# A change to a kernel

A Trainium2 kernel in raw Bass for eight cores. Each change is traced through the code before it is run; then its result is given, and at the end why.

## The inputs

From the reference program:

~~~python
kernel_name = 'mk_decoder_preln_d2_seqx_r4_fc1d6d'
~~~

The reference program's inputs, by name, type and shape, before any split over the cores:

~~~text
x: float32 [4, 512, 512]
ctx_1024: float32 [4, 512, 256]
L0_attn_weight_qkv: float32 [768, 512]
L0_attn_weight_proj: float32 [512, 512]
L0_xattn_Wq: float32 [128, 256]
L0_xattn_bq: float32 [128]
L0_xattn_Wk: float32 [128, 256]
L0_xattn_bk: float32 [128]
L0_ffn_w_gate: float32 [512, 2048]
L0_ffn_w_up: float32 [512, 2048]
L0_ffn_w_down: float32 [2048, 512]
L1_attn_Wq_down: float32 [384, 512]
L1_attn_q_ln_g: float32 [384]
L1_attn_q_ln_b: float32 [384]
L1_attn_Wq_up: float32 [3072, 384]
L1_attn_bq_up: float32 [3072]
L1_attn_Wkv_down: float32 [192, 512]
L1_attn_kv_ln_g: float32 [128]
L1_attn_kv_ln_b: float32 [128]
L1_attn_Wkv_up: float32 [4096, 128]
L1_attn_bkv_up: float32 [4096]
L1_attn_Wo: float32 [512, 2048]
L1_xattn_in_proj_w: float32 [512, 256]
L1_xattn_conv_w: float32 [512, 1, 4]
L1_xattn_conv_b: float32 [512]
L1_xattn_x_proj_w: float32 [48, 512]
L1_xattn_dt_proj_w: float32 [512, 16]
L1_xattn_dt_proj_b: float32 [512]
L1_xattn_A_log: float32 [512, 16]
L1_xattn_D: float32 [512]
L1_ffn_w1: float32 [1408, 512]
L1_ffn_w2: float32 [1408, 512]
L1_ffn_w3: float32 [512, 1408]
~~~

## The kernel

This version passes the check below. Parts that the changes do not touch are left out, as marked.

~~~python
from contextlib import ExitStack
import concourse.bass as bass
from concourse import mybir
F32 = mybir.dt.float32
F32R = mybir.dt.float32r
BF16 = mybir.dt.bfloat16
ALU = mybir.AluOpType
ACT = mybir.ActivationFunctionType
AX_X = mybir.AxisListType.X
NCORES = 8
P = 128
NB = 4
NT = 512
NP = NT // P
HALF = NT // 2
NOWN = HALF // P
D = 512
KD = D // P
# ... lines 19 to 26 left out
CT = DI // P
# ... lines 28 to 33 left out
H1, DN, DR, DV, QL, KVL = 16, 128, 64, 128, 384, 128
QK = QL + KVL + DR
KQ = QL // P
PAIRS = H1 // 2
# ... lines 38 to 40 left out
W1_CHUNKS = {"q": KQ, "kv": 1, "o": 2}
# ... lines 42 to 46 left out
NCHUNK, CH = 3 * CHUNKS, KD * FF1 // CHUNKS
# ... lines 48 to 56 left out
    def sb(name, shape, dt=F32):
        return ctx.enter_context(nc.sbuf_tensor(name, shape, dt))
# ... lines 59 to 65 left out
def mm3(pe, out, a, b, start=True, stop=True):
    pe.matmul(out, a[0], b[0], start=start, stop=False)
    pe.matmul(out, a[0], b[1], start=False, stop=False)
    return pe.matmul(out, a[1], b[0], start=False, stop=stop)
def lo_part(engine, out, full, hi):
    return engine.tensor_tensor(out, full, hi.bitcast(F32), ALU.subtract)
# ... lines 72 to 87 left out
        last = dve.bn_stats(f.stats[:, b, :], front_tile(g, b, p))
# ... lines 89 to 91 left out
        last = dve.bn_aggr(f.mv[:, b, :], f.stats[:, b, :])
# ... lines 93 to 98 left out
def stage_context(nc, g):
    with ExitStack() as ctx:
        sb, ps, sems = tensors(nc, ctx)
# ... lines 102 to 136 left out
        with nc.Block() as block:
            @block.sync
            def _(sp):
# ... lines 140 to 161 left out
            def _(act):
# ... lines 163 to 207 left out
            def _(pool):
# ... lines 209 to 217 left out
            def _(dve):
# ... lines 219 to 283 left out
            def _(pe):
# ... lines 285 to 302 left out
                for ct in range(CT):
                    pe.wait_ge(s["u_lo"], ct + 1)
                    done = mm3(pe, pa[2][0:48], xproj(ct), [us[:, h, ct] for h in range(2)], ct == 0, ct == CT - 1)
# ... lines 306 to 319 left out
def stage_front(nc, g):
    with ExitStack() as ctx:
        sb, ps, sems = tensors(nc, ctx)
# ... lines 323 to 333 left out
        kv = sb("att0_kv", [P, 2, NB, 2 * KV0 * DH0])
        att = sb("att0_att", [P, D])
        at = sb("att0_at", [P, 2, KD, P], F32R)
# ... lines 337 to 365 left out
        with nc.Block() as block:
            @block.sync
            def _(sp):
# ... lines 369 to 371 left out
                for q in range(NCHUNK):
                    weight, cols = chunk(q)
# ... lines 374 to 380 left out
            def _(act):
# ... lines 382 to 393 left out
                order = iter(range(NCHUNK))
# ... lines 395 to 479 left out
            def _(pool):
# ... lines 481 to 515 left out
            def _(dve):
# ... lines 517 to 555 left out
                def weighted(p):
                    dve.wait_ge(s["probs"], p + 1)
                    if p:
                        dve.wait_ge(s["att"], p)
                    for b in range(NB):
                        pr = probs[:, :, b:b + 1].rearrange("p (g r) o -> p g r o", g=KV0).to_broadcast([P, KV0, R0, DH0])
                        dve.tensor_tensor(heads(pv[:, b]), grouped(kv[:, p % 2, b, VO:]), pr, ALU.mult).then_inc(s["pv"], 1)
                def mlp_lo(t):
                    dve.wait_ge(fs["hi"], t + 1)
                    cols = slice(t * P, (t + 1) * P)
# ... lines 566 to 568 left out
                for p in range(NP + 3):
                    queries, end, cross, mlp = parts(p)
                    more = p + 1 < NP
# ... lines 572 to 603 left out
                        dve.tensor_tensor(g.X[:, p - 2], g.X[:, p - 2], op[:], ALU.add).then_inc(cs["x_add"], 1)
# ... lines 605 to 616 left out
                        dve.tensor_tensor(g.X[:, p - 1], g.X[:, p - 1], op[:], ALU.add).then_inc(s["x_add"], 1)
            @block.tensor
            def _(pe):
# ... lines 620 to 626 left out
                def turn1(n, t):
                    z = (cs, fs)[n]
                    bank = mlp_bank(t) if n else xp[1]
# ... lines 630 to 692 left out
def stage_ffn0(nc, g):
    with ExitStack() as ctx:
        sb, ps, sems = tensors(nc, ctx)
# ... lines 696 to 699 left out
        RING = 3
# ... lines 701 to 728 left out
        with nc.Block() as block:
            @block.sync
            def _(sp):
# ... lines 732 to 734 left out
                def load_chunk(q):
                    weight, cols = chunk(q)
# ... lines 737 to 739 left out
                def store_chunk(q):
                    weight, cols = chunk(q)
# ... lines 742 to 763 left out
            def _(pool):
# ... lines 765 to 770 left out
                    pool.tensor_tensor(dt, dt, g.soft_ln[:, ct], ALU.add).then_inc(s["sum"], 1)
# ... lines 772 to 790 left out
            def _(act):
# ... lines 792 to 802 left out
                def h_abs(v):
                    c, cols = unit(v)
# ... lines 805 to 808 left out
                def h_hi(v):
                    c, cols = unit(v)
# ... lines 811 to 841 left out
            def _(dve):
# ... lines 843 to 845 left out
                def compare(v):
                    _, cols = unit(v)
# ... lines 848 to 854 left out
                def rank_a(v):
                    _, cols = unit(v)
# ... lines 857 to 861 left out
                def rank_b(v):
                    _, cols = unit(v)
# ... lines 864 to 867 left out
                def select(v):
                    c, cols = unit(v)
# ... lines 870 to 874 left out
                def h_lo(v):
                    c, cols = unit(v)
# ... lines 877 to 936 left out
                    dve.tensor_tensor(g.X[:, t], g.X[:, t], op[t][:], ALU.add).then_inc(s["x_add"], 1)
# ... lines 938 to 945 left out
            def _(pe):
# ... lines 947 to 961 left out
                for c in range(C0):
                    x = lambda k: [xt[:, y, k] for y in range(2)]
                    for j in range(M):
# ... lines 965 to 969 left out
                        for which, bank in enumerate((gp, up)):
                            for k in range(KD):
                                at = (which * KD + k) * P
                                done = mm3(pe, bank[j % 2][:], [wgu[:, n % RING, y, at:at + P] for y in range(2)], x(k),
# ... lines 974 to 980 left out
def latent_down(nc, g, s):
    with ExitStack() as ctx:
        def sb(name, shape, dt=F32):
            return ctx.enter_context(nc.sbuf_tensor(name, shape, dt))
# ... lines 985 to 998 left out
        gb = sb("down_gb", [P, 2 * KQ + 2])
# ... lines 1000 to 1007 left out
        cols = lambda t: slice(t * P, (t + 1) * P)
# ... lines 1009 to 1012 left out
        with nc.Block() as block:
            @block.sync
            def _(sp):
# ... lines 1016 to 1023 left out
            def _(act):
# ... lines 1025 to 1051 left out
                def scale(c, half, out, done):
                    act.wait_ge(s["t_ps"], NCH * half + c + 1)
                    act.activation(out, turned_latent(c, half), ACT.Identity, bias=offset[c], scale=gain[c]).then_inc(done, 1)
                act.wait_ge(s["gb"], 1)
# ... lines 1056 to 1059 left out
                act.copy(g.kr[:], up[NCH][:]).then_inc(s["kr_hi"], 1)
                act.copy(g.kr_below[DR:], up[NCH][DR:]).then_inc(s["kr_hi"], 1)
                for c in range(KQ):
                    act.wait_ge(s["t_mul1"], c + 1)
                    act.copy(latent(c, 0, 1), scaled[:, 1, c]).then_inc(s["t_hi1"], 1)
# ... lines 1065 to 1068 left out
            def _(pool):
                for k in range(KD // 2, KD):
                    pool.wait_ge(s["w_hi"], k + 1)
                    lo_part(pool, wpart(1, k), wraw[:, k * QK:(k + 1) * QK], wpart(0, k)).then_inc(s["w_lo_b"], 1)
# ... lines 1073 to 1076 left out
                for c in range(NCH):
                    pool.wait_ge(s["t_mul0"], c + 1)
                    pool.wait_ge(s["t_hi0"], c + 1)
                    lo_part(pool, latent(c, 1, 0), scaled[:, 0, c], latent(c, 0, 0)).then_inc(s["t_lo"], 1)
                pair_lo(pool, g, "kv", 0, 0)
            @block.vector
            def _(dve):
                def x_lo(t):
                    dve.wait_ge(s["hi"], t + 1)
                    lo_part(dve, xt[:, 1, :, cols(t)], turned(t), xt[:, 0, :, cols(t)]).then_inc(s["lo"], 1)
                def key(t):
                    a, half = down[:, t, QL + KVL:], DR // 2
                    dve.tensor_tensor(kr[:, t, 0], a, table[:, 0, t], ALU.mult).then_inc(s["kr"], 1)
                    dve.tensor_tensor(kr2[:, t, 0:half], a[:, half:], table[:, 1, t, 0:half], ALU.mult).then_inc(s["kr"], 1)
                    dve.tensor_tensor(kr2[:, t, half:], a[:, 0:half], table[:, 1, t, half:], ALU.mult).then_inc(s["kr"], 1)
                    dve.wait_ge(s["kr"], 5 * t + 3)
                    dve.tensor_tensor(kr[:, t, 0], kr[:, t, 0], kr2[:, t], ALU.add).then_inc(s["kr"], 1)
                    dve.wait_ge(s["kr"], 5 * t + 4)
                    dve.tensor_copy(kr[:, t, 1], kr[:, t, 0]).then_inc(s["kr"], 1)
                for k in range(KD // 2):
                    dve.wait_ge(s["w_hi"], k + 1)
                    lo_part(dve, wpart(1, k), wraw[:, k * QK:(k + 1) * QK], wpart(0, k)).then_inc(s["w_lo_a"], 1)
                dve.wait_ge(s["load"], 32)
                dve.tensor_scalar(gb[:, 0:2 * KQ], gb[:, 0:2 * KQ], SCALE1, None, ALU.mult).then_inc(s["gb"], 1)
# ... lines 1101 to 1104 left out
                dve.tensor_scalar(g.bias[:, :, 0:3], g.bias[:, :, 0:3], SCALE1, None, ALU.mult).then_inc(g.s["consts"], 1)
                for t in range(NP):
# ... lines 1107 to 1117 left out
                    for n, part in enumerate(parts):
                        k = 2 * t + n
                        dve.tensor_scalar(part, part, mv[:, k, 0:1], rstd[:, k:k + 1], ALU.subtract, ALU.mult).then_inc(s["norm2"], 1)
                def multiply(c):
                    dve.wait_ge(s["t_ps"], NCH + c + 1)
                    dve.tensor_scalar(scaled[:, 1, c], turned_latent(c, 1), gain[c], offset[c], ALU.mult, ALU.add).then_inc(s["t_mul1"], 1)
                def low(c):
# ... lines 1125 to 1129 left out
                    lo_part(dve, latent(c, 1, 1), scaled[:, 1, c], latent(c, 0, 1)).then_inc(s["t_lo"], 1)
                dve.wait_ge(s["gb"], 1)
# ... lines 1132 to 1135 left out
                lo_part(dve, g.kr[below], up[NCH][below], g.kr[below]).then_inc(s["kr_lo"], 1)
# ... lines 1137 to 1143 left out
            def _(pe):
# ... lines 1145 to 1178 left out
def pair_load(sp, g, piece, r):
    at, size = W1_PIECES[piece]
    if r:
        sp.wait_ge(g.s[f"{piece}_lo"], W1_CHUNKS[piece] * r)
    sp.dma_start(g.raw[piece][:], g.dram["pair_w"][r, :, at:at + size]).then_inc(g.s[f"{piece}_load"], 16)
def pair_chunk(g, piece, r, h, k):
    at, size = W1_PIECES[piece]
    n = size // W1_CHUNKS[piece]
    return g.pair_w[:, r % 2, h, at + k * n:at + (k + 1) * n], g.raw[piece][:, k * n:(k + 1) * n]
def pair_hi(act, g, piece, r, k):
    out, raw = pair_chunk(g, piece, r, 0, k)
    act.wait_ge(g.s[f"{piece}_load"], 16 * (r + 1))
    act.copy(out, raw).then_inc(g.s[f"{piece}_hi"], 1)
def pair_lo(pool, g, piece, r, k):
    out, raw = pair_chunk(g, piece, r, 1, k)
    pool.wait_ge(g.s[f"{piece}_hi"], W1_CHUNKS[piece] * r + k + 1)
    lo_part(pool, out, raw, pair_chunk(g, piece, r, 0, k)[0]).then_inc(g.s[f"{piece}_lo"], 1)
def latent_heads(nc, g, s):
    with ExitStack() as ctx:
        def sb(name, shape, dt=F32):
            return ctx.enter_context(nc.sbuf_tensor(name, shape, dt))
        def ps(name, shape, dt=F32):
            return ctx.enter_context(nc.psum_tensor(name, shape, dt))
        U = 2
        rope, a_all = g.rope, g.a_all
        qn = sb("pair_qn", [P, 2, 2, NT], F32R)
        kn = sb("pair_kn", [P, 2, 2, NT], F32R)
        qr, swapped, rot = (sb(f"pair_{n}", [P, NT]) for n in ("qr", "qr_swapped", "rot"))
        qr_hi = sb("pair_qr_hi", [P, NT], F32R)
        qr1 = sb("pair_qr1", [P, 2, U, NT], F32R)
        qr2 = sb("pair_qr2", [P, 2, NT], F32R)
        v = sb("pair_v", [P, 2, NP, 2 * DV], F32R)
        pr_ = sb("pair_probs", [P, NP, NT])
        pt = sb("pair_pt", [P, 2, NP, NT], F32R)
        ot = sb("pair_ot", [P, 2, 2, NT], F32R)
        nmax, psum_, prec = (sb(f"pair_{n}", [P, NP]) for n in ("nmax", "psum", "prec"))
        loaded = sb("silu_loaded", [P, 1])
        NROW = 2
        rows_b, rows_c = sb("scan_rows_b", [P, NROW, NT]), sb("scan_rows_c", [P, NROW, HALF])
        da = sb("scan_da", [P, 2, NT])
        st = sb("scan_state", [P, 3, NT])
        sc = [ps(f"pair_s{k}", [P, NT]) for k in range(2)]
        tb = [ps(f"pair_t{k}", [P, NT]) for k in range(2)]
        gb = [ps(f"pair_g{k}", [P, NT]) for k in range(2)]
        ob = [ps(f"pair_o{k}", [P, NT]) for k in range(2)]
# ... lines 1224 to 1250 stand in the diff
            return bias(r, {"qn": 0, "kn": 3}[kind] + u)
        def W(r, h, at, n):
            return g.pair_w[:, r % 2, h, at:at + n]
        with nc.Block() as block:
            @block.sync
            def _(sp):
                def load_rows(n):
# ... lines 1258 to 1261 left out
                    sp.dma_start(rows_c[:, n % NROW], g.bc_dram[NS + n:NS + n + 1, HALF:].to_broadcast([P, HALF])).then_inc(rows_load[n % NROW], 16)
                def rotary(r):
                    half = DR // 2
                    sp.wait_ge(s["qr_in"], r + 1)
                    if r:
                        sp.wait_ge(s["rot"], r)
                    for k in range(2 * U):
                        sp.dma_start(swapped[k * half:(k + 1) * half], qr[(k ^ 1) * half:((k ^ 1) + 1) * half]).then_inc(s["qr_swap"], 16)
                    sp.wait_ge(s["qr_hi"], r + 1)
                    if r >= 2:
                        sp.wait_ge(s["s_ps"], U * NP * (r - 1))
                    for u in range(U):
                        for k in range(2):
                            sp.dma_start(qr1[k * DR:(k + 1) * DR, r % 2, u].bitcast(F32),
                                         qr_hi[u * DR:(u + 1) * DR].bitcast(F32)).then_inc(s["qr_dup"], 16)
                load_rows(0)
                for piece in ("q", "kv"):
                    pair_load(sp, g, piece, 1)
                rotary(0)
# ... lines 1281 to 1292 left out
            def _(pool):
# ... lines 1294 to 1301 left out
                def gate_rstd(tok):
                    rstd_of(pool, g, s, tok + 1, g.gate_mv[:, tok, 1:2], g.gate_rstd[:, tok:tok + 1])
                for piece in ("q", "kv"):
                    for k in range(W1_CHUNKS[piece]):
                        pair_lo(pool, g, piece, 1, k)
                dbu(0)
                for m in range(NSTEP):
                    n, ct = m // CT, m % CT
                    r = m // (U * CT)
# ... lines 1311 to 1315 left out
                    own = st[:, m % 3, HALF:]
# ... lines 1317 to 1319 left out
                    pool.tensor_tensor(g.y[:, ct], g.y[:, ct], own, ALU.add).then_inc(s["y"], 1)
                    at = m % (U * CT)
                    if r + 2 < PAIRS and at in split_at:
                        pair_lo(pool, g, split_at[at][0], r + 2, split_at[at][1])
                    if at < W1_CHUNKS["o"]:
                        pair_lo(pool, g, "o", r, at)
# ... lines 1326 to 1328 left out
            def _(act):
                def rotary(r):
                    act.wait_ge(s["rot"], r + 1)
                    if r:
# ... lines 1333 to 1352 stand in the diff
                    act.activation(da[:, n % 2], g.dt[:, n % CT], ACT.Exp, scale=a_all[:, n % CT, n // CT:n // CT + 1]).then_inc(s["da"], 1)
                def exp(n, q):
                    act.wait_ge(s["nmax"], n + 1)
                    act.activation(pr_[:, q], sc[q % 2][:], ACT.Exp, bias=nmax[:, q:q + 1],
                                   accum_out=psum_[:, q:q + 1]).then_inc(s["exp"], 1)
# ... lines 1358 to 1375 stand in the diff
                    more_pairs = r + 1 < PAIRS
                    for u in range(U):
                        more = more_pairs or u < U - 1
                        for q in range(NP):
                            n = NP * (U * r + u) + q
                            act.wait_ge(s["t_ps2"], n + 1)
                            act.copy(pt[:, 0, :, q * P:(q + 1) * P], tb[q % 2][:].rearrange("p (k q) -> p k q", k=NP)).then_inc(s["pt_hi"], 1)
                            if u and more and q:
                                exp(n + NP - 1, q - 1)
                            if more:
                                decay(n)
                            if u == 0 and q:
                                if q >= 2:
# ... lines 1389 to 1401 stand in the diff
                                    act.wait_ge(s["w_ps"], NP * r)
                                pair_hi(act, g, "o", r + 1, at - (U * NP - W1_CHUNKS["o"]))
                        if more:
                            exp(NP * (U * r + u + 2) - 1, NP - 1)
                        else:
                            for n in range(CT * NS - CT, CT * NS):
                                decay(n)
# ... lines 1409 to 1419 stand in the diff
                def rotate_a(r):
                    dve.wait_ge(s["qr_in"], r + 1)
                    if r:
                        dve.wait_ge(s["qr_hi"], r)
                        dve.wait_ge(s["qr_lo"], r)
                    dve.tensor_tensor(rot[:], qr[:], rope[:, 0], ALU.mult).then_inc(s["rot1"], 1)
                def rotate_b(r):
# ... lines 1427 to 1429 left out
                    dve.wait_ge(s["rot2"], r + 1)
                    dve.tensor_tensor(rot[:], rot[:], swapped[:], ALU.add).then_inc(s["rot"], 1)
                def rotate_lo(r):
                    dve.wait_ge(s["qr_hi"], r + 1)
# ... lines 1434 to 1451 stand in the diff
                def normalise(n, u, q):
                    dve.wait_ge(s["exp"], n + 1)
                    dve.reciprocal(prec[:, q:q + 1], psum_[:, q:q + 1]).then_inc(s["prec"], 1)
                    if u == 0:
                        dve.wait_ge(s["prec"], n + 1)
                        dve.tensor_scalar(pr_[:, q], pr_[:, q], prec[:, q:q + 1], None, ALU.mult).then_inc(norm_sem[0], 1)
                def add(r, tok, out):
                    dve.wait_ge(s["w_ps"], NP * r + tok + 1)
                    if r:
                        dve.wait_ge(s["x_add"], NP * r)
                    dve.tensor_tensor(g.X[:, tok], g.X[:, tok], out[:], ALU.add).then_inc(s["x_add"], 1)
                def scan(n):
                    dve.wait_ge(s["da"], n + 1)
# ... lines 1465 to 1475 stand in the diff
                    if q:
                        normalise(q - 1, 0, q - 1)
                normalise(NP - 1, 0, NP - 1)
                for r in range(PAIRS):
                    more_pairs = r + 1 < PAIRS
                    for u in range(U):
                        more = more_pairs or u < U - 1
                        for q in range(NP):
                            n = NP * (U * r + u) + q
                            dve.wait_ge(s["pt_hi"], n + 1)
                            lo_part(dve, pt[:, 1, :, q * P:(q + 1) * P], tb[q % 2][:].rearrange("p (k q) -> p k q", k=NP),
# ... lines 1487 to 1517 stand in the diff
                    add(PAIRS - 1, tok, last_bank[tok])
                    dve.wait_ge(s["x_add"], NP * (PAIRS - 1) + tok + 1)
                    dve.bn_stats(g.gate_stats[:, tok, :], g.X[:, tok]).then_inc(s["stats"], 1)
                    dve.wait_ge(s["stats"], tok + 1)
# ... lines 1522 to 1543 stand in the diff
                        last = mm3(pe, out[:], [W(r, h, KVO + u * DN, DN) for h in range(2)], [g.ckv[:, h] for h in range(2)])
                    else:
                        at = {"qn": u, "qr": 2}[kind] * P
                        for k in range(KQ):
                            last = mm3(pe, out[:], [W(r, h, k * 3 * P + at, P) for h in range(2)],
                                       [g.cq[:, h, k] for h in range(2)], k == 0, k == KQ - 1)
# ... lines 1550 to 1556 stand in the diff
                    if n >= 2:
                        pe.wait_ge(s["exp"], n - 1)
                    cols = slice(q * P, (q + 1) * P)
                    mm3(pe, sc[q % 2][:], [qn[:, u, h, cols] for h in range(2)], [kn[:, u, h] for h in range(2)], True, False)
                    pe.matmul(sc[q % 2][:], qr1[:, r % 2, u, cols], g.kr[:], start=False, stop=False)
                    lanes = slice(u * DR, (u + 1) * DR)
                    pe.matmul(sc[q % 2][:], qr2[lanes, r % 2, cols], (g.kr_below if u else g.kr)[lanes], start=False,
                              stop=True).then_inc(s["s_ps"], 1)
                def project(r, tok, out, heads=range(U)):
                    if tok == 0:
                        pe.wait_ge(s["ot_lo"], U * r + heads[-1] + 1)
                        pe.wait_ge(s["o_lo"], W1_CHUNKS["o"] * (r + 1))
                    cols = slice(tok * P, (tok + 1) * P)
                    for u in heads:
                        last = mm3(pe, out[:], [ot[:, u, h, cols] for h in range(2)],
# ... lines 1572 to 1579 stand in the diff
                    more_pairs = r + 1 < PAIRS
                    for u in range(U):
                        for q in range(NP):
                            n = NP * (U * r + u) + q
                            pe.wait_ge(norm_sem[u], NP * r + q + 1)
                            if n >= 2:
                                pe.wait_ge(s["pt_lo"], n - 1)
                            for k in range(NP):
                                turned = pe.transpose(tb[q % 2][:, k * P:(k + 1) * P], pr_[:, q, k * P:(k + 1) * P], g.ident[:])
# ... lines 1589 to 1617 stand in the diff
    with ExitStack() as ctx:
        sb, ps, sems = tensors(nc, ctx)
        s1 = sems("down", "load norm xt hi lo w_hi w_lo_a w_lo_b d_ps d_in stats var eps rstd norm2 t_ps t_mul0 t_mul1 t_hi0 t_hi1 kv_mul1 kv_hi1 t_lo gb kr kr_ps kr_hi kr_lo")
        g.s = sems("pair", "c_load a_exp consts q_load q_hi q_lo kv_load kv_hi kv_lo o_load o_hi o_lo rows0 rows1 dbu da scan z y f_ps f_hi f_lo "
                           "qr_in qr_swap rot1 rot2 rot qr_hi qr_lo qr_dup s_ps nmax exp prec norm_dve norm_act t_ps2 pt_hi pt_lo o_ps ot_hi ot_lo w_ps x_add stats var eps rstd")
        g.raw = {piece: sb(f"pair_raw_{piece}", [P, size]) for piece, (_, size) in W1_PIECES.items()}
        g.pair_w = sb("pair_w", [P, 2, 2, WPAIR], F32R)
        g.bias = sb("pair_bias", [P, PAIRS, 7])
        g.rope = sb("pair_rope", [P, 2, NT])
        g.a_all = sb("scan_a_all", [P, CT, NS])
        g.cq = sb("latent_cq", [P, 2, KQ, NT], F32R)
# ... lines 1629 to 1633 left out
def stage_last(nc, g):
    with ExitStack() as ctx:
        sb, ps, sems = tensors(nc, ctx)
        gs = sems("gate", "norm silu gated t_ps x_add")
        s = sems("ffn1", "stats var eps rstd idb a_step xq t_ps t_in g_ps u_ps sg h hmax b_step hq1 hq ht_ps ht_in o_ps x_out")
        NTILE = NOWN
        wq = sb("wq", [P, 3, KD * FF1], BF16)
        gate = sb("gate_xn", [P, NP, HALF])
# ... lines 1642 to 1665 left out
        with nc.Block() as block:
            @block.sync
            def _(sp):
# ... lines 1669 to 1675 left out
            def _(act):
# ... lines 1677 to 1679 left out
                act.copy(idb[:], g.ident[:]).then_inc(s["idb"], 1)
                def x_in(t):
# ... lines 1682 to 1684 left out
                    act.copy(xt[:], tp[:, HB * P:(HB + KD) * P].rearrange("p (c t) -> p c t", c=KD)).then_inc(s["t_in"], 1)
# ... lines 1686 to 1691 left out
                def h_in(t, n, a, k):
                    act.wait_ge(s["ht_ps"], 2 * t + n + 1)
                    act.copy(ht[:, a:a + k], tp[:, 0:k * P].rearrange("p (c t) -> p c t", c=k)).then_inc(s["ht_in"], 1)
# ... lines 1695 to 1697 left out
                for t in range(NTILE):
                    if t + 1 < NTILE:
                        silu(t + 1)
                    if t:
                        act.wait_ge(s["o_ps"], t)
# ... lines 1703 to 1705 left out
            def _(pool):
# ... lines 1707 to 1709 left out
            def _(dve):
# ... lines 1711 to 1716 left out
                def x_add(t):
                    dve.wait_ge(gs["t_ps"], t + 1)
                    dve.tensor_tensor(X[:, t, :], X[:, t, :], turned_y[t][:], ALU.add).then_inc(gs["x_add"], 1)
                def x_stats(t):
                    dve.wait_ge(gs["x_add"], t + 1)
# ... lines 1722 to 1724 left out
                def x_quant(t):
# ... lines 1726 to 1729 left out
                    dve.tensor_scalar(xn[:], X[:, t, :], mv[:, t, 0:1], one(rstd), ALU.subtract, ALU.mult).then_inc(s["a_step"], 1)
# ... lines 1731 to 1738 left out
                    dve.tensor_scalar(xn[:], xn[:], one(xs), MAGIC, ALU.mult, ALU.add).then_inc(s["a_step"], 1)
# ... lines 1740 to 1742 left out
                    dve.tensor_scalar(xq[:], xn[:], MAGIC, 127.0, ALU.subtract, ALU.min).then_inc(s["xq"], 1)
# ... lines 1744 to 1747 left out
                def hidden(t):
# ... lines 1749 to 1766 left out
                    dve.tensor_scalar(h[:], h[:], hs[:], MAGIC, ALU.mult, ALU.add).then_inc(s["hq1"], 1)
# ... lines 1768 to 1770 left out
                    dve.tensor_scalar(hq[:], h[:], MAGIC, 127.0, ALU.subtract, ALU.min).then_inc(s["hq"], 1)
# ... lines 1772 to 1785 left out
            def _(pe):
# ... lines 1787 to 1845 left out
def decoder(nc, a):
    with ExitStack() as ctx:
        sb, ps, sems = tensors(nc, ctx)
# ... lines 1849 to 1866 left out
        with ExitStack() as scan:
            g.dt, g.u = (right(scan, n, [P, CT, NT]) for n in ("scan_dt", "scan_u"))
            down = ExitStack()
            _, _, sems = tensors(nc, down)
# ... lines 1871 to 1876 left out
            with ExitStack() as early:
                _, _, sems = tensors(nc, early)
# ... lines 1879 to 1882 left out
                with ExitStack() as front:
# ... lines 1884 to 1889 left out
                    _, _, sems = tensors(nc, front)
# ... lines 1891 to 1900 left out
def layouts(v, core):
    import numpy as np
    batch, half = core // 2, core % 2
# ... lines 1904 to 1910 left out
    order = [batch] + [b for b in range(NB) if b != batch]
# ... lines 1912 to 1965 left out
def kernel(**inputs):
# ... lines 1967 to 1977 left out
    for core in range(NCORES):
        batch, half = core // 2, core % 2
        out[batch, half * HALF:(half + 1) * HALF] = np.roll(r.results[core]["out_dram"], half * HALF, 1)
    return out
~~~

## The check

Each version is built for the chip and then run in the instruction-level simulator with its race detector on. The run must end, and the outputs must be finite and agree with the reference within bounds. A version can fail by a data race, a semaphore race, a deadlock, NaN or inf, wrong values, a read of memory that it has not written, or a refusal by the build. The simulator fills memory that was never written with NaN and refuses most reads of bytes that still belong to an earlier tile. The race detector takes semaphore waits and drains, with what follows from them, as order. Queue order serves between TensorE's matmuls and transposes, except in the row-tile case below; on another engine it does not order a compute instruction's write after an earlier compute instruction's read, whatever the distance. It also counts as data races, when nothing orders them, two engines on one PSUM bank and 32-partition quadrant, reads included; two matmuls from different row tiles of one tiling mode into one bank and quadrant; and two Pool instructions in which different Q7 cores both read or both write the same 16 partitions, the cores being counted from each operand's start partition. A wait on an engine's compute instruction covers its earlier compute instructions. Most reads of SBUF or PSUM bytes last written under another tensor's name are refused, padding included.

## Change 1, to the kernel above

~~~diff
--- before.py
+++ after.py
@@ -1224,27 +1224,35 @@
         KVO, OO = W1_PIECES["kv"][0], W1_PIECES["o"][0]
         rows_load = (s["rows0"], s["rows1"])
         DUP, SWAP = 16 * 2 * U, 16 * 2 * U
-        split_at = {0: ("kv", 0), 1: ("q", 0), 3: ("q", 1), 4: ("q", 2)}
-        out_bank = (1, 1, 0, 1)
+        split_at = {1: ("q", 0), 2: ("kv", 0), 3: ("q", 1), 4: ("q", 2)}
+        project_at = {1: 0, 2: 1, 4: 2, 5: 3}
+        add_at = {2: 0, 3: 1, 5: 2, 6: 3}
+        out_bank = (1, 0, 1, 0)
         last_bank = gb + sc
-        FILLS = [("qr", 0, 0), ("kn", 0, 0), ("qn", 0, 0), ("kn", 1, 0), ("qn", 1, 0), ("v", 0, 0), ("v", 0, 1)]
-        NF = len(FILLS)
-        HI = [kind != "qr" for kind, _, _ in FILLS]
-        NHI = sum(HI)
-        QN = [FILLS.index(("qn", u, 0)) for u in range(U)]
-        def side(u, q):
-            order = {1: 3, 3: 4} if u else {0: 0, 2: 1, 3: 2}
-            return [order[q]] if q in order else []
-        def behind(u):
-            return [5, 6] if u else []
+        def fills_of(r, at):
+            more = r + 1 < PAIRS
+            if at == 0:
+                return [("v", 0, r), ("v", 1, r)]
+            if at == 1 and r == 0:
+                return [("qr", 0, 1)]
+            if at in (2, 3, 5, 6) and more:
+                return [(("kn", "qn")[at in (3, 6)], at // NP, r + 1)]
+            if at == 7 and r + 2 < PAIRS:
+                return [("qr", 0, r + 2)]
+            return []
+        FIRST = [("qr", 0, 0), ("kn", 0, 0), ("qn", 0, 0), ("kn", 1, 0), ("qn", 1, 0)]
+        FILLS = FIRST + [f for r in range(PAIRS) for at in range(U * NP) for f in fills_of(r, at)]
+        SPLIT = [f for f in FILLS if f[0] != "qr"]
+        place = {f: n for n, f in enumerate(FILLS)}
+        split_place = {f: n for n, f in enumerate(SPLIT)}
         norm_sem = (s["norm_dve"], s["norm_act"])
-        def target(kind, u, x):
+        def target(kind, u):
             if kind == "v":
-                return v[:, :, 2 * x:2 * x + 2, :]
+                return v[:, :, 2 * u:2 * u + 2, :]
             return (qn if kind == "qn" else kn)[:, u]
-        def bank(r, f):
-            b = gb[(NF * r + f) % 2]
-            return b[:].rearrange("p (t d) -> p t d", t=2) if FILLS[f][0] == "v" else b[:]
+        def bank(f):
+            b = gb[place[f] % 2]
+            return b[:].rearrange("p (t d) -> p t d", t=2) if f[0] == "v" else b[:]
         def bias(r, c):
             return g.bias[:, r, c:c + 1]
         def bias_of(r, kind, u):
@@ -1333,20 +1341,23 @@
                         act.wait_ge(s["qr_dup"], DUP * r)
                         act.wait_ge(s["qr_lo"], r)
                     act.copy(qr_hi[:], rot[:]).then_inc(s["qr_hi"], 1)
-                def fill(r, f):
-                    kind, u, x = FILLS[f]
-                    act.wait_ge(s["f_ps"], NF * r + f + 1)
+                def fill(f):
+                    kind, u, r = f
+                    act.wait_ge(s["f_ps"], place[f] + 1)
                     if kind == "qr":
                         if r:
                             act.wait_ge(s["qr_swap"], SWAP * r)
                             act.wait_ge(s["rot1"], r)
-                        act.activation(qr[:], bank(r, f), ACT.Identity, bias=bias(r, 2)).then_inc(s["qr_in"], 1)
+                        act.activation(qr[:], bank(f), ACT.Identity, bias=bias(r, 2)).then_inc(s["qr_in"], 1)
                         return
                     if kind == "v":
-                        last = act.copy(target(kind, u, x)[:, 0], bank(r, f))
+                        last = act.copy(target(kind, u)[:, 0], bank(f))
                     else:
-                        last = act.activation(target(kind, u, x)[:, 0], bank(r, f), ACT.Identity, bias=bias_of(r, kind, u))
+                        last = act.activation(target(kind, u)[:, 0], bank(f), ACT.Identity, bias=bias_of(r, kind, u))
                     last.then_inc(s["f_hi"], 1)
+                def output(r, u):
+                    act.wait_ge(s["o_ps"], U * r + u + 1)
+                    act.activation(ot[:, u, 0], ob[0][:], ACT.Identity, bias=bias(r, 5 + u)).then_inc(s["ot_hi"], 1)
                 def decay(n):
                     if n >= 2:
                         act.wait_ge(s["scan"], n - 1)
@@ -1358,18 +1369,15 @@
                 def norm(r, u, q):
                     act.wait_ge(s["prec"], NP * (U * r + u) + q + 1)
                     act.activation(pr_[:, q], pr_[:, q], ACT.Copy, scale=prec[:, q:q + 1]).then_inc(norm_sem[1], 1)
-                for f in range(NF):
-                    fill(0, f)
-                    if f == 1:
+                for n, f in enumerate(FIRST):
+                    fill(f)
+                    if n == 1:
                         pair_hi(act, g, "o", 0, 1)
-                    if f == 3:
+                    if n == 3:
                         rotary(0)
-                    if f >= 3:
-                        k = f - 3
-                        if k < KQ:
-                            pair_hi(act, g, "q", 1, k)
-                        else:
-                            pair_hi(act, g, "kv", 1, 0)
+                for k in range(KQ):
+                    pair_hi(act, g, "q", 1, k)
+                pair_hi(act, g, "kv", 1, 0)
                 for q in range(NP):
                     exp(q, q)
                 for r in range(PAIRS):
@@ -1389,13 +1397,14 @@
                                     norm(r, 1, q - 2)
                                 exp(n + NP - 1, q - 1)
                             at = NP * u + q
-                            if more_pairs:
-                                if at == 2:
-                                    rotary(r + 1)
-                                for f in side(u, q):
-                                    fill(r + 1, f)
+                            if q == 0 and r + u:
+                                output(*divmod(U * r + u - 1, U))
+                            if more_pairs and at == 2:
+                                rotary(r + 1)
+                            for f in fills_of(r, at):
+                                fill(f)
                             if r + 2 < PAIRS and at in split_at:
-                                act.wait_ge(s["f_ps"], NF * (r + 1))
+                                act.wait_ge(s["f_ps"], place["v", 1, r] + 1)
                                 pair_hi(act, g, split_at[at][0], r + 2, split_at[at][1])
                             if more_pairs and at >= U * NP - W1_CHUNKS["o"]:
                                 if r:
@@ -1409,11 +1418,7 @@
                         if u == 0:
                             norm(r, 1, NP - 2)
                             norm(r, 1, NP - 1)
-                        act.wait_ge(s["o_ps"], U * r + u + 1)
-                        act.activation(ot[:, u, 0], ob[0][:], ACT.Identity, bias=bias(r, 5 + u)).then_inc(s["ot_hi"], 1)
-                        if more_pairs:
-                            for f in behind(u):
-                                fill(r + 1, f)
+                output(PAIRS - 1, U - 1)
                 act.activation(loaded[:], g.one[:], ACT.Silu)
             @block.vector
             def _(dve):
@@ -1434,18 +1439,22 @@
                     if r >= 2:
                         dve.wait_ge(s["s_ps"], U * NP * (r - 1))
                     lo_part(dve, qr2[:, r % 2], rot[:], qr_hi[:]).then_inc(s["qr_lo"], 1)
-                def fill(r, f):
-                    kind, u, x = FILLS[f]
+                def fill(f):
+                    kind, u, r = f
                     if kind == "qr":
                         return
-                    dve.wait_ge(s["f_hi"], NHI * r + sum(HI[:f]) + 1)
-                    out, hi = target(kind, u, x)[:, 1], target(kind, u, x)[:, 0]
+                    dve.wait_ge(s["f_hi"], split_place[f] + 1)
+                    out, hi = target(kind, u)[:, 1], target(kind, u)[:, 0]
                     if kind == "v":
-                        last = lo_part(dve, out, bank(r, f), hi)
+                        last = lo_part(dve, out, bank(f), hi)
                     else:
-                        last = dve.scalar_tensor_tensor(out=out, in0=bank(r, f), scalar=bias_of(r, kind, u), in1=hi.bitcast(F32),
+                        last = dve.scalar_tensor_tensor(out=out, in0=bank(f), scalar=bias_of(r, kind, u), in1=hi.bitcast(F32),
                                                         op0=ALU.add, op1=ALU.subtract)
                     last.then_inc(s["f_lo"], 1)
+                def output(r, u):
+                    dve.wait_ge(s["ot_hi"], U * r + u + 1)
+                    dve.scalar_tensor_tensor(out=ot[:, u, 1], in0=ob[0][:], scalar=bias(r, 5 + u),
+                                             in1=ot[:, u, 0].bitcast(F32), op0=ALU.add, op1=ALU.subtract).then_inc(s["ot_lo"], 1)
                 def maximum(n, q):
                     dve.wait_ge(s["s_ps"], n + 1)
                     dve.tensor_reduce(nmax[:, q:q + 1], sc[q % 2][:], AX_X, ALU.max, negate=True).then_inc(s["nmax"], 1)
@@ -1465,11 +1474,11 @@
                     dve.wait_ge(s["dbu"], n + 1)
                     dve.tensor_tensor_scan(st[:, n % 3], da[:, n % 2], st[:, n % 3], 0.0, ALU.mult, ALU.add).then_inc(s["scan"], 1)
                 rotate_a(0)
-                for f in range(NF):
-                    fill(0, f)
-                    if f == 3:
+                for n, f in enumerate(FIRST):
+                    fill(f)
+                    if n == 3:
                         rotate_b(0)
-                    if f == 4:
+                    if n == 4:
                         rotate_lo(0)
                 for q in range(NP):
                     maximum(q, q)
@@ -1487,31 +1496,30 @@
                                     pt[:, 0, :, q * P:(q + 1) * P]).then_inc(s["pt_lo"], 1)
                             if more:
                                 maximum(n + NP, q)
-                            if u == 0 and r:
-                                add(r - 1, q, ob[out_bank[q]])
+                            at = NP * u + q
+                            if r and at in add_at:
+                                tok = add_at[at]
+                                add(r - 1, tok, ob[out_bank[tok]])
                             if more:
                                 scan(n)
                             if more and q:
                                 normalise(n + NP - 1, (u + 1) % U, q - 1)
+                            if q == 0 and r + u:
+                                output(*divmod(U * r + u - 1, U))
                             if more_pairs:
-                                if u == 0 and q == 1:
+                                if at == 1:
                                     rotate_a(r + 1)
                                     rotate_b(r + 1)
-                                if u == 0 and q == 2:
+                                if at == 2:
                                     rotate_lo(r + 1)
-                                for f in side(u, q):
-                                    fill(r + 1, f)
+                            for f in fills_of(r, at):
+                                fill(f)
                         if more:
                             normalise(NP * (U * r + u + 2) - 1, (u + 1) % U, NP - 1)
                         else:
                             for n in range(CT * NS - CT, CT * NS - 2):
                                 scan(n)
-                        dve.wait_ge(s["ot_hi"], U * r + u + 1)
-                        dve.scalar_tensor_tensor(out=ot[:, u, 1], in0=ob[0][:], scalar=bias(r, 5 + u),
-                                                 in1=ot[:, u, 0].bitcast(F32), op0=ALU.add, op1=ALU.subtract).then_inc(s["ot_lo"], 1)
-                        if more_pairs:
-                            for f in behind(u):
-                                fill(r + 1, f)
+                output(PAIRS - 1, U - 1)
                 for tok in range(NP):
                     if tok in (0, 2):
                         scan(CT * NS - 2 + tok // 2)
@@ -1522,22 +1530,20 @@
                     dve.bn_aggr(g.gate_mv[:, tok, :], g.gate_stats[:, tok, :]).then_inc(s["var"], 1)
             @block.tensor
             def _(pe):
-                def fill(r, f):
-                    kind, u, x = FILLS[f]
-                    if f < 2:
-                        if r:
-                            pe.wait_ge(s["f_lo"], NHI * r - 1 + f)
-                    elif FILLS[f - 2][0] == "qr":
-                        pe.wait_ge(s["qr_in"], r + 1)
-                    else:
-                        pe.wait_ge(s["f_lo"], NHI * r + sum(HI[:f - 2]) + 1)
-                    if f in (0, 1):
-                        piece = "kv" if f else "q"
-                        pe.wait_ge(s[f"{piece}_lo"], W1_CHUNKS[piece] * (r + 1))
-                    out = gb[(NF * r + f) % 2]
+                def fill(f):
+                    kind, u, r = f
+                    if place[f] >= 2:
+                        before = FILLS[place[f] - 2]
+                        if before[0] == "qr":
+                            pe.wait_ge(s["qr_in"], before[2] + 1)
+                        else:
+                            pe.wait_ge(s["f_lo"], split_place[before] + 1)
+                    piece = "q" if kind[0] == "q" else "kv"
+                    pe.wait_ge(s[f"{piece}_lo"], W1_CHUNKS[piece] * (r + 1))
+                    out = gb[place[f] % 2]
                     if kind == "v":
                         for half in range(2):
-                            tok = (2 * x + half) * P
+                            tok = (2 * u + half) * P
                             last = mm3(pe, out[:, half * 2 * DV:(half + 1) * 2 * DV], [g.ckv[:, h, tok:tok + P] for h in range(2)],
                                        [W(r, h, KVO + 2 * DN, 2 * DV) for h in range(2)])
                     elif kind == "kn":
@@ -1550,7 +1556,7 @@
                     last.then_inc(s["f_ps"], 1)
                 def scores(r, u, q):
                     if q == 0:
-                        pe.wait_ge(s["f_lo"], NHI * r + sum(HI[:QN[u]]) + 1)
+                        pe.wait_ge(s["f_lo"], split_place["qn", u, r] + 1)
                         pe.wait_ge(s["qr_dup"], DUP * (r + 1))
                         pe.wait_ge(s["qr_lo"], r + 1)
                     n = NP * (U * r + u) + q
@@ -1572,8 +1578,23 @@
                                    [W(r, h, OO + u * D, D) for h in range(2)], u == 0, u == U - 1)
                     if heads[-1] == U - 1:
                         last.then_inc(s["w_ps"], 1)
-                for f in range(NF):
-                    fill(0, f)
+                def weighted(r, u, half):
+                    h0 = U * r + u
+                    pe.wait_ge(s["pt_lo"], NP * h0 + 2 * half + 2)
+                    if half == 0:
+                        pe.wait_ge(s["f_lo"], split_place["v", 1, r] + 1)
+                        if h0:
+                            pe.wait_ge(s["ot_lo"], h0)
+                        if r:
+                            pe.wait_ge(s["x_add"], NP * (r - 1) + (4 if u else 2))
+                    cols = slice(half * HALF, (half + 1) * HALF)
+                    for k in range(NP):
+                        done = mm3(pe, ob[0][:, cols], [v[:, h, k, u * DV:(u + 1) * DV] for h in range(2)],
+                                   [pt[:, h, k, cols] for h in range(2)], k == 0, k == NP - 1)
+                    if half:
+                        done.then_inc(s["o_ps"], 1)
+                for f in FIRST:
+                    fill(f)
                 for q in range(NP):
                     scores(0, 0, q)
                 for r in range(PAIRS):
@@ -1589,29 +1610,24 @@
                             turned.then_inc(s["t_ps2"], 1)
                             if more_pairs or u < U - 1:
                                 scores(r + (u + 1) // U, (u + 1) % U, q)
-                            if u == 0 and r:
-                                used = NP * (r - 1) + (0, 1, 0, 2)[q]
-                                if used:
-                                    pe.wait_ge(s["x_add"], used)
-                                project(r - 1, q, ob[out_bank[q]])
-                            if u and not more_pairs:
-                                project(r, q, last_bank[q], [0])
-                            if more_pairs:
-                                for f in side(u, q):
-                                    fill(r + 1, f)
-                        pe.wait_ge(s["pt_lo"], NP * (U * r + u) + NP)
-                        pe.wait_ge(s["f_lo"], NHI * (r + 1))
-                        if U * r + u:
-                            pe.wait_ge(s["ot_lo"], U * r + u)
-                        if u == 0 and r:
-                            pe.wait_ge(s["x_add"], NP * (r - 1) + 3)
-                        for k in range(NP):
-                            done = mm3(pe, ob[0][:], [v[:, h, k, u * DV:(u + 1) * DV] for h in range(2)],
-                                       [pt[:, h, k] for h in range(2)], k == 0, k == NP - 1)
-                        done.then_inc(s["o_ps"], 1)
-                        if more_pairs:
-                            for f in behind(u):
-                                fill(r + 1, f)
+                            at = NP * u + q
+                            if q == 0 and r + u:
+                                weighted(*divmod(U * r + u - 1, U), 1)
+                            for f in fills_of(r, at):
+                                fill(f)
+                            if r and at in project_at:
+                                tok = project_at[at]
+                                if tok >= 2:
+                                    pe.wait_ge(s["x_add"], NP * (r - 1) + tok - 1)
+                                if tok == 3:
+                                    pe.wait_ge(s["ot_lo"], U * r + 1)
+                                project(r - 1, tok, ob[out_bank[tok]])
+                            if q == NP - 1:
+                                weighted(r, u, 0)
+                            if u and q and not more_pairs:
+                                for tok in ((0,), (1, 2), (3,))[q - 1]:
+                                    project(r, tok, last_bank[tok], [0])
+                weighted(PAIRS - 1, U - 1, 1)
                 for tok in range(NP):
                     project(PAIRS - 1, tok, last_bank[tok], [U - 1])
 def stage_latent1(nc, g, down):
~~~

### Trace

Step 1. The diff, hunk by hunk.
- Tables: `split_at` moves kv from at=0 to at=2 and q0 to at=1. `project_at` and `add_at` are new. `out_bank` becomes (1,0,1,0). `FILLS` becomes one global list with `place` and `split_place`, over banks `gb`.
- ACT: `fill(f)` waits on `place`. `output(r,u)` is new. The first fills are cut to 5, and the pair-1 `pair_hi` calls follow them. In the loop, output moves from the unit's end to the next unit's q=0, and the weight wait becomes `place["v",1,r]+1`.
- DVE: the same fill and output moves, and adds go by `add_at`.
- PE: fill waits use `place`. `weighted` computes attention output in two column halves of `ob[0]`, half 0 at q=3 and half 1 at the next q=0. Projections go by `project_at`.

Step 2. Fill list. Places: 0 qr0, 1 kn0, 2 qn0, 3 kn1, 4 qn1, 5 and 6 v of pair 0, 7 qr1, 8 kn0 r1, 9 qn0 r1, 10 kn1, 11 qn1, 12 qr2, 13 and 14 v r1. Is a `gb` bank rewritten before it is read? Place 8 waits on f_lo for place 6. Place 9 waits `qr_in` >= 2 for place 7. Place 14 waits `qr_in` >= 3 for place 12. DVE's lo follows `f_hi`, so ACT and DVE never share the bank unordered. The line `pe.wait_ge(s["f_lo"], split_place[before] + 1)` settles it.

Step 3. Fill targets. kn0/qn0 of r+1 are filled at at=2,3, while scores(r,0) ran during at=4..7 of r-1. kn1/qn1 are filled at at=5,6, after scores(r,1) at at=0..3. v of r is filled at at=0, after `weighted(r-1,1,1)` in PE order. ACT's `f_ps` wait covers those earlier PE reads. The readers come later: scores(r+1,0,0) at at=4 waits on qn0, and `weighted(r,u,0)` waits on v1. No overlap here.

Step 4. Rotary. qr of r+2 is written at at=7 after `qr_swap` >= 64(r+2) and `rot1` >= r+2, so the old qr has been consumed. For r=0, qr1 is filled by ACT at at=1, and DVE's `rotate_a(1)` at at=1 waits for it. ACT does not need DVE's rotation before that point. SP's loop is in lines left out, so how its rotary and pair loads interleave is not visible and is not guessed at.

Step 5. Weights. The slot r%2 is overwritten for r+2 from at=1. Its q uses for r ended at at=6 of r-1, and kv uses end with v1 at at=0. The wait on `place["v",1,r] + 1` covers both. q_lo for r+2 comes at Pool at=4, before qr(r+2) at at=7.

Step 6. `pt` between units. `weighted` half 0 waits `pt_lo` >= 4*h0+2 and reads columns 0..255 at q=3. Half 1 waits for 4*h0+4 and reads 256..511 at the next q=0. ACT rewrites columns 0..127 after the transposes of the next q=0, which follow half 0 on PE. It rewrites 256..383 after the transposes at q=2, which follow half 1. TensorE completes matmuls in order, as the Trainium skill's TensorE page states, so `t_ps2` proves both reads done.

Step 7. PSUM `ob[0]`. Half 1's start clears the bits of the whole bank, but half 0's group is closed and its data is kept, as the Trainium skill's PSUM page states. Timeline for r>=1:
- at=0: half 1 of (r-1,1), then output.
- at=2: tok 1 projection. tok 0 at at=1 already waited `ot_lo` >= 2r.
- at=3: `weighted(r,0,0)` waits `x_add` >= 4(r-1)+2, which DVE's add at at=3 supplies.
- at=4: half 1 of (r,0).
- at=5: tok 3 waits `ot_lo` >= 2r+1.
- at=7: `weighted(r,1,0)` waits `x_add` >= 4(r-1)+4.

`ob[1]` holds tok 0, then tok 2 with an `x_add` wait. The banks themselves are protected.

Step 8. The SBUF side of the same interleaving: what do the late projections read? The buffer is `ot = sb("pair_ot", [P, 2, 2, NT], F32R)`, indexed by head u and hi/lo, with no pair index. `project(r-1, tok, ...)` with default heads reads `[ot[:, u, h, cols] for h in range(2)]` for u=0 and 1, and it needs the values of pair r-1.

Writers: ACT `output(r, u)` runs `act.wait_ge(s["o_ps"], U * r + u + 1)`, then writes the whole of `ot[:, u, 0]`. DVE writes `ot[:, u, 1]` after `ot_hi`.

Take r=1, u=1, q=0, so at=4 and n=12. PE issues the transposes, then scores(2,0,0). Then `weighted(*divmod(U * r + u - 1, U), 1)` is weighted(1,0,1), whose last matmul raises `o_ps` to 3. No fill follows at at=4. `project_at[4]` = 2 then waits `x_add` >= 0+2-1 = 1 and runs `project(0, 2, ob[1])`, which reads `ot[:, 0, :, 256:384]`.

ACT at at=4 runs `output(*divmod(2, 2))` = output(1,0). It waits `o_ps` >= 3, which weighted(1,0,1) satisfies ahead of the projection, and it writes `ot[:, 0, 0]` over all 512 columns.

Step 9. Does another wait order that pair? ACT's waits before the write at n=12 are `t_ps2` >= 13 and `o_ps` >= 3, along with decay's scan wait. Both PE increments precede project(0,2) on the queue, so neither covers it. The projection's `x_add` >= 1 was met by DVE's add at at=2. `project` waits on `ot_lo` only at tok 0. Nothing orders the PE read and the ACT write either way. The same holds for DVE's write of `ot[:, 0, 1]`, which waits only for `ot_hi` >= 3.

Step 10. tok 3 at at=5: `pe.wait_ge(s["ot_lo"], U * r + 1)` with r=1 asks for 3, that is, output(1,0) finished. So project(0,3) reads head 0 of pair 1 at columns 384..511 against pair 0's output weights. This access is ordered and gives wrong numbers in X for token tile 3. It recurs for r=1..7. The earlier schedule projected all four tokens of r-1 within u=0, before any output of (r,0), so the single buffer sufficed there.

Step 11. Remaining places. In the last pair, head-0 projections go into gb0 at q=1, gb1 and sc0 at q=2, and sc1 at q=3. The last fills were drained by the `f_lo` wait in weighted(7,0,0). sc0 and sc1 are free because `norm_sem[1]` follows the exps. tok 0 waits `ot_lo` >= 15, which DVE supplies at q=0. Groups stay alone in their banks. No cycle of waits shows in the printed lines.

Step 12. Weighing. Two faults share one cause: `ot` for head 0 is overwritten while two token tiles of the previous pair still need it. The tok 2 read against ACT's write at r=1, at=4 is unordered on every schedule, and a detector built on semaphore order should report it there. The tok 3 misread is ordered, comes one step later, and would show only in the final comparison. The forecast is a data race on `pair_ot`, with wrong values behind it.

Verdict before the run: it fails with a data race (chance of passing: 3 in 100).

### Result

The version failed with a data race.

~~~text
RaceCondition: Single-core race (core 0)
WRITE(pair_ot) without proper synchronization with prior op READ(pair_ot) which is PE instruction #1579, but this WRITE is only synchronized with PE instructions through #1577.
Prior Instruction I-6545 :  PE Matmult out=[dt.float32@pair_o1_set:[[512, 128], [1, 512]]] in=[dt.float32r@pair_w_set+4352:[[10752, 128], [1, 512]], dt.float32r@pair_ot_set+256:[[2048, 128], [1, 128]]] start_tensor_calc=False stop_tensor_calc=False tile_size=(128, 128) tile_position=(0, 0) 
Current Instruction I-4568 : ACT Activation wait:S[pair_o_ps]>=3 out=[dt.float32r@pair_ot_set:[[2048, 128], [1, 512]]] in=[dt.float32@pair_o0_set:[[512, 128], [1, 512]], dt.float32@pair_bias_set+12:[[56, 128], [1, 1]], 1, 0] func=ActivationFunctionType.Identity  update:S[pair_ot_hi]++1
~~~

## Trying a fix

Steps 8 and 9 found it: PE #1579 is the second matmul of `project(0, 2, ob[1])`, reading `pair_ot` from column 256; ACT's `output(1, 0)` waits `pair_o_ps` >= 3, covering PE only through #1577. Both late projections must precede `weighted(r, 0, 1)`; step 10's misread then closes too.

~~~diff
--- before.py
+++ after.py
@@ -1226,7 +1226,7 @@
         DUP, SWAP = 16 * 2 * U, 16 * 2 * U
         split_at = {1: ("q", 0), 2: ("kv", 0), 3: ("q", 1), 4: ("q", 2)}
-        project_at = {1: 0, 2: 1, 4: 2, 5: 3}
-        add_at = {2: 0, 3: 1, 5: 2, 6: 3}
-        out_bank = (1, 0, 1, 0)
+        project_at = {1: 0, 2: 1, 3: 2, 4: 3}
+        add_at = {2: 0, 3: 1, 4: 2, 5: 3}
+        out_bank = (1, 0, 1, 1)
         last_bank = gb + sc
         def fills_of(r, at):
@@ -1612,15 +1612,13 @@
                                 scores(r + (u + 1) // U, (u + 1) % U, q)
                             at = NP * u + q
+                            if r and at in project_at:
+                                tok = project_at[at]
+                                if tok >= 2:
+                                    pe.wait_ge(s["x_add"], NP * (r - 1) + 2 * tok - 3)
+                                project(r - 1, tok, ob[out_bank[tok]])
                             if q == 0 and r + u:
                                 weighted(*divmod(U * r + u - 1, U), 1)
                             for f in fills_of(r, at):
                                 fill(f)
-                            if r and at in project_at:
-                                tok = project_at[at]
-                                if tok >= 2:
-                                    pe.wait_ge(s["x_add"], NP * (r - 1) + tok - 1)
-                                if tok == 3:
-                                    pe.wait_ge(s["ot_lo"], U * r + 1)
-                                project(r - 1, tok, ob[out_bank[tok]])
                             if q == NP - 1:
                                 weighted(r, u, 0)
~~~

Token 3 now runs at at=4 ahead of `weighted(r, 0, 1)`, so `o_ps` >= 2r+1 covers every old `ot` read. Tokens 2 and 3 reuse `ob[1]` after `x_add` reaches 4(r-1)+1 and 4(r-1)+3; DVE reaches the latter add before its output, so no wait cycle shows. `ob[0]` stays free for both halves. No space is added. The main risk is a hidden fault in left-out SP or Pool lines. Chance of passing: 86 in 100.

The patched version passed the check.

The run confirms that the patched order closes the reported race and hides no other in the simulator; the patched version was not run on a chip. The patch cures the fault: tile 3 also regains the old pair's head 0. Tiles 2 and 3 are projected one place earlier than in change 1, still one place later than in the passing kernel, and half 1 of `(r, 0)` now queues behind tile 2's add. "Must precede" is too strong: a pair index in `ot` would also keep the values apart.

## Why change 1 failed

The deciding rule comes from the message and the code: a wait covers PE instructions only up to the one that increments. In the passing kernel all four projections of `r-1` preceded the matmuls whose end `output(r, 0)` waited for, so that same wait protected `ot`.

A chip would be harmed: in the failing version token tile 3 waits `ot_lo` >= 2r+1, so it surely reads the new pair's head 0 (not run).

The trace in hindsight. The trace's forecast was right, and steps 8 and 9 decided it.

Step 1 is false in "q0 to at=1": `split_at` already had `1: ("q", 0)`, and only kv moved, from 0 to 2. Nothing later uses it.

Step 10's second fault, tile 3, is real by the code, though no run showed it alone. The patched version does not have it, since `project(r-1, 3)` now comes before `weighted(r, 0, 1)` on PE.

Step 4 left SP's loop open because its lines are left out; the patched version's pass settles that doubt for the simulator only.

To carry over. When a change delays the readers of a buffer past the point where the next iteration writes it, compare the buffer's index with the iterations now alive, and check that a wait before the write covers the last delayed read. An added wait on the new writer, such as `ot_lo` >= 2r+1 here, can even force the wrong data.
